# A change to a kernel

A Trainium2 kernel in raw Bass. Each change is traced through the code before it is run; then its result is given, and at the end why.

## The inputs

From the reference program:

~~~python
kernel_name = 'mk_adj_preln_d1_adj_r2_d83e45'
_drawn_inputs = setup_inputs
def setup_inputs(seed: int=0):
    np.random.seed(seed)
    _w = jnp.asarray
    def _rec_inputs():
        import jax
        import jax.numpy as jnp
        _gk = jax.random.key(seed)
        x = -0.0005207 + 1.001 * jax.random.normal(jax.random.fold_in(_gk, 1), (16, 512, 128), jnp.float32)
        _a = jax.random.bernoulli(jax.random.fold_in(_gk, 2), 0.015625, (16, 512, 512))
        _a = jnp.logical_or(_a, jnp.swapaxes(_a, -1, -2))
        _a = jnp.logical_or(_a, jnp.eye(512, dtype=bool))
        _af = _a.astype(jnp.float32)
        _af = _af * jax.random.uniform(jax.random.fold_in(_gk, 3), (16, 512, 512), jnp.float32, 0.05, 1)
        adj = _af
        return (x, adj)
    x, adj = _rec_inputs()
    def _L0_gnn_setup():
        import jax, jax.numpy as jnp
        import numpy as np
        B, N, F = (8, 512, 128)
        OUT, REL = (128, 16)
        NADJ = 7
        key = jax.random.key(seed)
        k0, k1, k2, k3, k4 = jax.random.split(key, 5)
        features = jax.random.normal(k0, (B, N, F), dtype=jnp.float32)
        A1 = jax.random.uniform(k1, (B, N, N), dtype=jnp.float32)
        A2 = jax.random.uniform(k2, (B, N, N), dtype=jnp.float32)
        W = jax.random.normal(k3, (NADJ, F + REL, OUT), dtype=jnp.float32) * 0.05
        W_edges = jnp.ones((NADJ, REL), dtype=jnp.float32)
        b = jax.random.uniform(k4, (N, OUT), dtype=jnp.float32, minval=-0.05, maxval=0.05)
        return {'features': features, 'A1': A1, 'A2': A2, 'W': W, 'W_edges': W_edges, 'b': b}
    _L0_gnn_all = _L0_gnn_setup()
    _L0_gnn_in = {k: v for k, v in _L0_gnn_all.items() if k in ('W', 'W_edges', 'b')}
    del _L0_gnn_all
    return {'x': x, 'adj': adj, 'L0_gnn_W': _L0_gnn_in['W'], 'L0_gnn_W_edges': _L0_gnn_in['W_edges'], 'L0_gnn_b': _L0_gnn_in['b']}
def setup_inputs(seed=0):
    import zlib
    import numpy as np
    out = dict(_drawn_inputs(seed))
    spreads = {'L0_gnn_W_edges': (1.0, 0.2)}
    factors = {'L0_gnn_b': 7.198}
    for name, (base, spread) in spreads.items():
        noise = np.random.default_rng([zlib.crc32(name.encode()), seed]).standard_normal(out[name].shape)
        drawn = base * np.exp(spread * noise) if base else spread * noise
        out[name] = jnp.asarray(drawn.astype(out[name].dtype))
    for name, factor in factors.items():
        out[name] = (out[name] * factor).astype(out[name].dtype)
    return out
~~~

## The kernel

This version passes the check below.

~~~python
from contextlib import ExitStack
import concourse.bass as bass
from concourse import mybir
ALU = mybir.AluOpType
ACT = mybir.ActivationFunctionType
F32 = mybir.dt.float32
F32R = mybir.dt.float32r
EPS = 1e-5
P = 128
H_RELS = (2, 5, 6)
AT_RELS = (3, 4)
A_RELS = (0, 1)
ORDER = H_RELS + AT_RELS + A_RELS
NPROD = len(ORDER)
NPB = 4
ORDER_A = A_RELS + AT_RELS
POOL_CHUNKS = 2
def gnn_kernel(nc: bass.Bass, x: bass.AP, xT: bass.AP, adj: bass.AP, adjT: bass.AP, W: bass.AP,
               W_edgesT: bass.AP, biasT: bass.AP, outT: bass.AP):
    B, N, F = x.shape
    R, FE, O = W.shape
    REL = FE - F
    C = N // P
    assert F == P and O == P and N == C * P and N <= 512 and R == NPROD and B % 2 == 0 and B >= 6
    x_dram = x.rearrange("b (c p) f -> b p c f", p=P)
    adj_dram = adj.rearrange("b (c p) m -> b p c m", p=P)
    adjT_dram = adjT.rearrange("b (c p) n -> b p c n", p=P)
    with ExitStack() as ctx:
        def sb(name, shape, dt=F32):
            return ctx.enter_context(nc.sbuf_tensor(name, shape, dt))
        def pair(name, shape, dt=F32):
            return [sb(f"{name}{i}", shape, dt) for i in range(2)]
        def bank(name):
            return ctx.enter_context(nc.psum_tensor(name, [P, 512], F32))
        def sem(name):
            return ctx.enter_context(nc.semaphore(name))
        x_sb = pair("x_sb", [P, C, F])
        xT_sb = pair("xT_sb", [P, N])
        adj_sb = pair("adj_sb", [P, C, N])
        adjT_sb = pair("adjT_sb", [P, C, N])
        norm = pair("norm", [P, C, F])
        h_hi = pair("h_hi", [P, C, F], F32R)
        h_lo = pair("h_lo", [P, C, F], F32R)
        hT_hi = pair("hT_hi", [P, N], F32R)
        hT_lo = pair("hT_lo", [P, N], F32R)
        a_hi = pair("a_hi", [P, C, N], F32R)
        a_lo = pair("a_lo", [P, C, N], F32R)
        aT_hi = pair("aT_hi", [P, C, N], F32R)
        aT_lo = pair("aT_lo", [P, C, N], F32R)
        x_bias = pair("x_bias", [P, N])
        sums = pair("sums", [P, 2, C])
        sum_parts = pair("sum_parts", [P, C, 2, 2, 2])
        sumsT = pair("sumsT", [8, N], F32R)
        best = pair("best", [P, N])
        o_sb = pair("o_sb", [P, N])
        stats = sb("stats", [P, C, 6])
        mean_var = sb("mean_var", [P, C, 2])
        var_eps = sb("var_eps", [P, C])
        std = sb("std", [P, C])
        rstd = sb("rstd", [P, C])
        wait_carrier = sb("wait_carrier", [P, 1])
        gT_hi = sb("gT_hi", [P, N], F32R)
        gT_lo = sb("gT_lo", [P, N], F32R)
        g_hi = sb("g_hi", [P, N], F32R)
        g_lo = sb("g_lo", [P, N], F32R)
        ident = sb("ident", [P, P])
        w_sb = sb("w_sb", [P, R, O])
        w_hi = sb("w_hi", [P, R, O], F32R)
        w_lo = sb("w_lo", [P, R, O], F32R)
        w_rel = sb("w_rel", [REL, R, O])
        w_edge = sb("w_edge", [REL, R])
        bias_sb = sb("bias_sb", [P, N])
        c_col = sb("c_col", [P, R])
        c_hi = sb("c_hi", [P, R], F32R)
        c_lo = sb("c_lo", [P, R])
        c_parts = sb("c_parts", [P, 4, 2, 2, 2])
        c_rows = sb("c_rows", [8, 4, O], F32R)
        bank_gT = bank("bank_gT")
        bank_g = bank("bank_g")
        bank_h = bank("bank_h")
        bank_s = bank("bank_s")
        bank_p = [bank(f"bank_p{i}") for i in range(NPB)]
        x_in = [sem(f"x_in{i}") for i in range(2)]
        xT_in = [sem(f"xT_in{i}") for i in range(2)]
        adj_in = [sem(f"adj_in{i}") for i in range(2)]
        adjT_in = [sem(f"adjT_in{i}") for i in range(2)]
        stored = [sem(f"stored{i}") for i in range(2)]
        adj0_in = [sem(f"adj0_in{c}") for c in range(C)]
        wrel_in = sem("wrel_in")
        w_in = sem("w_in")
        bias_in = sem("bias_in")
        ident_zeroed = sem("ident_zeroed")
        ident_ready = sem("ident_ready")
        w_hi_ready = sem("w_hi_ready")
        w_lo_ready = sem("w_lo_ready")
        c_psum = sem("c_psum")
        c_step = sem("c_step")
        crow_psum = sem("crow_psum")
        crow_ready = sem("crow_ready")
        stats_done = sem("stats_done")
        aggr_done = sem("aggr_done")
        vareps_ready = sem("vareps_ready")
        std_ready = sem("std_ready")
        rstd_ready = sem("rstd_ready")
        norm_ready = sem("norm_ready")
        hhi_ready = sem("hhi_ready")
        hlo_ready = sem("hlo_ready")
        xb_ready = sem("xb_ready")
        ahi_ready = sem("ahi_ready")
        alo_ready = sem("alo_ready")
        aThi_ready = sem("aThi_ready")
        aTlo_pool = sem("aTlo_pool")
        aTlo_dve = sem("aTlo_dve")
        hT_psum = sem("hT_psum")
        hThi_ready = sem("hThi_ready")
        hTlo_ready = sem("hTlo_ready")
        sumhi_ready = sem("sumhi_ready")
        sumlo_ready = sem("sumlo_ready")
        sumsT_psum = sem("sumsT_psum")
        sumsT_ready = sem("sumsT_ready")
        gT_psum = sem("gT_psum")
        gThi_ready = sem("gThi_ready")
        gTlo_ready = sem("gTlo_ready")
        g_psum = sem("g_psum")
        ghi_ready = sem("ghi_ready")
        glo_ready = sem("glo_ready")
        prod_psum = sem("prod_psum")
        best_begun = sem("best_begun")
        best_done = sem("best_done")
        out_ready = sem("out_ready")
        NBEST = NPROD - 1
        DVE_CHUNKS = C - POOL_CHUNKS
        FIRST, LAST = 2, B - 2
        def landed(b, q, skipped=0):
            return (b - q) * 8 + 16 * (1 - skipped)
        def pipeline(engine_type, step):
            for b in range(FIRST):
                step(b, b % 2, b == 0, False)
            with nc.Fori(FIRST // 2, LAST // 2, engines=[engine_type], hint_back_edge=True) as two:
                for q in range(2):
                    step(two * 2 + q, q, False, False)
            for b in range(LAST, B):
                step(b, b % 2, False, b == B - 1)
        block = ctx.enter_context(nc.Block())
        @block.sync
        def _(sp):
            def load(b, q):
                sp.wait_ge(norm_ready, b - 1)
                sp.dma_start(x_sb[q][:, :, :], x_dram[b]).then_inc(x_in[q], 16)
                sp.wait_ge(alo_ready, (b - 1) * C)
                sp.dma_start(adj_sb[q][:, :, :], adj_dram[b]).then_inc(adj_in[q], 16)
                sp.wait_ge(aTlo_pool, (b - 1) * POOL_CHUNKS)
                sp.wait_ge(aTlo_dve, (b - 1) * DVE_CHUNKS)
                sp.dma_start(adjT_sb[q][:, :, :], adjT_dram[b]).then_inc(adjT_in[q], 16)
                sp.wait_ge(xb_ready, b - 1)
                sp.dma_start(xT_sb[q][:, :], xT[b]).then_inc(xT_in[q], 16)
            def store(b, q):
                sp.wait_ge(out_ready, b + 1)
                sp.dma_start(outT[b], o_sb[q][:, :]).then_inc(stored[q], 16)
            def step(b, q, first, last):
                if not (isinstance(b, int) and b + 2 >= B):
                    load(b + 2, q)
                if not first:
                    store(b - 1, 1 - q)
            sp.dma_start(x_sb[0][:, :, :], x_dram[0]).then_inc(x_in[0], 16)
            for c in range(C):
                sp.dma_start(adj_sb[0][:, c, :], adj_dram[0][:, c, :]).then_inc(adj0_in[c], 16)
            sp.dma_start(w_sb[:, :, :], W[:, :F, :].rearrange("r f o -> f r o")).then_inc(w_in, 16)
            sp.dma_start(w_edge[:, :], W_edgesT).then_inc(wrel_in, 16)
            sp.dma_start(w_rel[:, :, :], W[:, F:, :].rearrange("r d o -> d r o")).then_inc(wrel_in, 16)
            sp.dma_start(adjT_sb[0][:, :, :], adjT_dram[0]).then_inc(adjT_in[0], 16)
            sp.dma_start(xT_sb[0][:, :], xT[0]).then_inc(xT_in[0], 16)
            sp.dma_start(bias_sb[:, :], biasT).then_inc(bias_in, 16)
            sp.dma_start(x_sb[1][:, :, :], x_dram[1]).then_inc(x_in[1], 16)
            sp.dma_start(adj_sb[1][:, :, :], adj_dram[1]).then_inc(adj_in[1], 16)
            sp.dma_start(adjT_sb[1][:, :, :], adjT_dram[1]).then_inc(adjT_in[1], 16)
            sp.dma_start(xT_sb[1][:, :], xT[1]).then_inc(xT_in[1], 16)
            pipeline(mybir.EngineType.SP, step)
            store(B - 1, (B - 1) % 2)
            for q in range(2):
                sp.wait_ge(stored[q], 16 * (B // 2))
        @block.gpsimd
        def _(pool):
            def split_adj_lo(b, q, again):
                if again:
                    pool.wait_ge(gT_psum, b - 1)
                for c in range(C):
                    pool.wait_ge(ahi_ready, b * C + c + 1)
                    nc.gpsimd.tensor_tensor(a_lo[q][:, c, :], adj_sb[q][:, c, :], a_hi[q][:, c, :].bitcast(F32),
                                            ALU.subtract).then_inc(alo_ready, 1)
            def split_adjT_lo(b, q, again):
                if again:
                    pool.wait_ge(g_psum, b - 1)
                for c in range(POOL_CHUNKS):
                    pool.wait_ge(aThi_ready, b * C + c + 1)
                    nc.gpsimd.tensor_tensor(aT_lo[q][:, c, :], adjT_sb[q][:, c, :], aT_hi[q][:, c, :].bitcast(F32),
                                            ALU.subtract).then_inc(aTlo_pool, 1)
            def add_bias(b, q, again):
                pool.wait_ge(xT_in[q], landed(b, q))
                if again:
                    pool.wait_ge(out_ready, b - 1)
                nc.gpsimd.tensor_tensor(x_bias[q][:, :], xT_sb[q][:, :], bias_sb[:, :], ALU.add).then_inc(xb_ready, 1)
            def finish(b, q, again):
                pool.wait_ge(xb_ready, b + 1)
                if again:
                    pool.wait_ge(stored[q], landed(b, q, 1))
                pool.wait_ge(best_done, (b + 1) * NBEST)
                nc.gpsimd.tensor_tensor(o_sb[q][:, :], best[q][:, :], x_bias[q][:, :], ALU.add).then_inc(out_ready, 1)
            def step(b, q, first, last):
                nb, nq, again = b + 1, 1 - q, not first
                if not first:
                    finish(b - 1, nq, not (isinstance(b, int) and b <= 2))
                if not last:
                    split_adj_lo(nb, nq, again)
                    add_bias(nb, nq, again)
                    split_adjT_lo(nb, nq, again)
            nc.gpsimd.memset(ident[:, :], 0.0).then_inc(ident_zeroed, 1)
            pool.wait_ge(ident_zeroed, 1)
            nc.gpsimd.affine_select(out=ident[:, :], in_=ident[:, :], compare_op=ALU.not_equal, fill=1.0,
                                    base=0, pattern=[[-1, P]], channel_multiplier=1).then_inc(ident_ready, 1)
            split_adj_lo(0, 0, False)
            split_adjT_lo(0, 0, False)
            pool.wait_ge(bias_in, 16)
            add_bias(0, 0, False)
            pipeline(mybir.EngineType.Pool, step)
            finish(B - 1, (B - 1) % 2, True)
        @block.scalar
        def _(act):
            def std_of(b):
                act.wait_ge(vareps_ready, b + 1)
                nc.scalar.activation(std[:, :], var_eps[:, :], ACT.Sqrt).then_inc(std_ready, 1)
            def split_adj(b, q, chunks, again):
                for c in chunks:
                    if isinstance(b, int) and b == 0:
                        act.wait_ge(adj0_in[c], 16)
                    elif c == 0:
                        act.wait_ge(adj_in[q], landed(b, q, 1 - q))
                    if again and c == 0:
                        act.wait_ge(gT_psum, b - 1)
                        act.wait_ge(sumlo_ready, b - 1)
                    nc.scalar.activation(a_hi[q][:, c, :], adj_sb[q][:, c, :], ACT.Copy,
                                         accum_out=sums[q][:, 0, c:c + 1]).then_inc(ahi_ready, 1)
            def split_adjT(b, q, again):
                act.wait_ge(adjT_in[q], landed(b, q))
                if again:
                    act.wait_ge(g_psum, b - 1)
                for c in range(C):
                    nc.scalar.activation(aT_hi[q][:, c, :], adjT_sb[q][:, c, :], ACT.Copy,
                                         accum_out=sums[q][:, 1, c:c + 1]).then_inc(aThi_ready, 1)
            def split_h(b, q, again):
                act.wait_ge(norm_ready, b + 1)
                if again:
                    act.wait_ge(g_psum, b - 1)
                nc.scalar.activation(h_hi[q][:, :, :], norm[q][:, :, :], ACT.Relu).then_inc(hhi_ready, 1)
            def split_hT(b, q, again):
                act.wait_ge(hT_psum, b + 1)
                if again:
                    act.wait_ge(prod_psum, (b - 2) * NPROD + len(H_RELS))
                nc.scalar.activation(hT_hi[q][:, :], bank_h[:, 0:N], ACT.Relu).then_inc(hThi_ready, 1)
            def split_gT(b, first):
                act.wait_ge(gT_psum, b + 1)
                if not first:
                    act.wait_ge(prod_psum, b * NPROD - len(A_RELS))
                nc.scalar.activation(gT_hi[:, :], bank_gT[:, 0:N], ACT.Copy).then_inc(gThi_ready, 1)
            def split_g(b, first):
                act.wait_ge(g_psum, b + 1)
                if not first:
                    act.wait_ge(prod_psum, b * NPROD)
                nc.scalar.activation(g_hi[:, :], bank_g[:, 0:N], ACT.Copy).then_inc(ghi_ready, 1)
            def begin_best(b, q, again):
                r = ORDER[0]
                act.wait_ge(prod_psum, b * NPROD + 1)
                if again:
                    act.wait_ge(out_ready, b - 1)
                nc.scalar.activation(best[q][:, :], bank_p[0][:, 0:N], ACT.Identity,
                                     bias=c_col[:, r:r + 1]).then_inc(best_begun, 1)
            def copy_sumsT(b, q, again):
                act.wait_ge(sumsT_psum, b + 1)
                if again:
                    act.wait_ge(prod_psum, (b - 1) * NPROD)
                nc.scalar.activation(sumsT[q][:, :], bank_s[0:8, 0:N], ACT.Copy).then_inc(sumsT_ready, 1)
            def step(b, q, first, last):
                nb, nq, again = b + 1, 1 - q, not first
                if not last:
                    split_adj(nb, nq, range(0, 3), again)
                    std_of(nb)
                split_gT(b, first)
                if not last:
                    split_h(nb, nq, again)
                    split_adj(nb, nq, range(3, C), again)
                begin_best(b, q, not (isinstance(b, int) and b < 2))
                if not last:
                    split_adjT(nb, nq, again)
                split_g(b, first)
                if first:
                    copy_sumsT(0, 0, False)
                if not last:
                    split_hT(nb, nq, again)
                    copy_sumsT(nb, nq, again)
            std_of(0)
            split_adj(0, 0, range(0, 2), False)
            split_h(0, 0, False)
            split_adj(0, 0, range(2, C), False)
            act.wait_ge(w_in, 16)
            nc.scalar.activation(w_hi[:, :, :], w_sb[:, :, :], ACT.Copy).then_inc(w_hi_ready, 1)
            split_hT(0, 0, False)
            split_adjT(0, 0, False)
            act.wait_ge(c_step, 1)
            pipeline(mybir.EngineType.Activation, step)
        @block.vector
        def _(dve):
            def layernorm(b, q, again):
                dve.wait_ge(x_in[q], landed(b, q))
                for c in range(C):
                    last = nc.vector.bn_stats(stats[:, c, :], x_sb[q][:, c, :])
                last.then_inc(stats_done, 1)
                dve.wait_ge(stats_done, b + 1)
                nc.vector.memset(wait_carrier[:, :], 0.0)
                for c in range(C):
                    last = nc.vector.bn_aggr(mean_var[:, c, :], stats[:, c, :])
                last.then_inc(aggr_done, 1)
                dve.wait_ge(aggr_done, b + 1)
                nc.vector.tensor_scalar(var_eps[:, :], mean_var[:, :, 1], EPS, None, ALU.add).then_inc(vareps_ready, 1)
                dve.wait_ge(std_ready, b + 1)
                nc.vector.reciprocal(rstd[:, :], std[:, :]).then_inc(rstd_ready, 1)
                dve.wait_ge(rstd_ready, b + 1)
                if again:
                    dve.wait_ge(hT_psum, b - 1)
                    dve.wait_ge(hhi_ready, b - 1)
                for c in range(C):
                    last = nc.vector.tensor_scalar(norm[q][:, c, :], x_sb[q][:, c, :], mean_var[:, c, 0:1],
                                                   rstd[:, c:c + 1], ALU.subtract, ALU.mult)
                last.then_inc(norm_ready, 1)
            def split_h_lo(b, q):
                dve.wait_ge(hhi_ready, b + 1)
                nc.vector.scalar_tensor_tensor(out=h_lo[q][:, :, :], in0=norm[q][:, :, :], scalar=0.0,
                                               in1=h_hi[q][:, :, :].bitcast(F32), op0=ALU.max,
                                               op1=ALU.subtract).then_inc(hlo_ready, 1)
            def split_hT_lo(b, q):
                dve.wait_ge(hThi_ready, b + 1)
                nc.vector.scalar_tensor_tensor(out=hT_lo[q][:, :], in0=bank_h[:, 0:N], scalar=0.0,
                                               in1=hT_hi[q][:, :].bitcast(F32), op0=ALU.max,
                                               op1=ALU.subtract).then_inc(hTlo_ready, 1)
            def split_adjT_lo(b, q):
                for c in range(POOL_CHUNKS, C):
                    dve.wait_ge(aThi_ready, b * C + c + 1)
                    nc.vector.tensor_tensor(aT_lo[q][:, c, :], adjT_sb[q][:, c, :], aT_hi[q][:, c, :].bitcast(F32),
                                            ALU.subtract).then_inc(aTlo_dve, 1)
            def split_gT_lo(b):
                dve.wait_ge(gThi_ready, b + 1)
                nc.vector.tensor_tensor(gT_lo[:, :], bank_gT[:, 0:N], gT_hi[:, :].bitcast(F32),
                                        ALU.subtract).then_inc(gTlo_ready, 1)
            def split_g_lo(b):
                dve.wait_ge(ghi_ready, b + 1)
                nc.vector.tensor_tensor(g_lo[:, :], bank_g[:, 0:N], g_hi[:, :].bitcast(F32),
                                        ALU.subtract).then_inc(glo_ready, 1)
            def split_sums(b, q, again):
                dve.wait_ge(ahi_ready, (b + 1) * C)
                dve.wait_ge(aThi_ready, (b + 1) * C)
                if again:
                    dve.wait_ge(sumsT_psum, b - 1)
                parts = sum_parts[q]
                s = sums[q][:, :, :].rearrange("p d c -> p c d")
                for copy in range(2):
                    last = nc.vector.tensor_copy(parts[:, :, copy, :, 0].bitcast(F32R), s)
                last.then_inc(sumhi_ready, 1)
                dve.wait_ge(sumhi_ready, b + 1)
                for copy in range(2):
                    last = nc.vector.tensor_tensor(parts[:, :, copy, :, 1], s, parts[:, :, copy, :, 0],
                                                   ALU.subtract)
                last.then_inc(sumlo_ready, 1)
            def take_best(b, q, i):
                r = ORDER[i]
                if i == 1:
                    dve.wait_ge(best_begun, b + 1)
                else:
                    dve.wait_ge(best_done, b * NBEST + i - 1)
                dve.wait_ge(prod_psum, b * NPROD + i + 1)
                if r in H_RELS:
                    op = nc.vector.scalar_tensor_tensor(out=best[q][:, :], in0=bank_p[i % NPB][:, 0:N],
                                                        scalar=c_col[:, r:r + 1], in1=best[q][:, :],
                                                        op0=ALU.add, op1=ALU.max)
                else:
                    op = nc.vector.tensor_tensor(best[q][:, :], bank_p[i % NPB][:, 0:N], best[q][:, :], ALU.max)
                op.then_inc(best_done, 1)
            def step(b, q, first, last):
                nb, nq, again = b + 1, 1 - q, not first
                if not last:
                    layernorm(nb, nq, again)
                split_gT_lo(b)
                if not last:
                    split_h_lo(nb, nq)
                take_best(b, q, 1)
                take_best(b, q, 2)
                if not last:
                    split_adjT_lo(nb, nq)
                    split_sums(nb, nq, again)
                split_g_lo(b)
                if not last:
                    split_hT_lo(nb, nq)
                for i in range(3, NPROD):
                    take_best(b, q, i)
            layernorm(0, 0, False)
            split_h_lo(0, 0)
            nc.vector.memset(c_parts[:, :, :, :, :], 0.0)
            dve.wait_ge(c_psum, 1)
            nc.vector.tensor_copy(c_col[:, :], bank_g[:, 0:R]).then_inc(c_step, 1)
            dve.wait_ge(c_step, 1)
            nc.vector.tensor_copy(c_hi[:, :], c_col[:, :]).then_inc(c_step, 1)
            dve.wait_ge(c_step, 2)
            nc.vector.tensor_tensor(c_lo[:, :], c_col[:, :], c_hi[:, :].bitcast(F32), ALU.subtract).then_inc(c_step, 1)
            dve.wait_ge(c_step, 3)
            for d, rels in enumerate((A_RELS, AT_RELS)):
                for copy, part in enumerate((c_hi[:, :].bitcast(F32), c_lo[:, :])):
                    for s in range(2):
                        last = nc.vector.tensor_copy(c_parts[:, 2 * d:2 * d + 2, copy, d, s],
                                                     part[:, rels[0]:rels[0] + 2])
            last.then_inc(c_step, 1)
            dve.wait_ge(w_hi_ready, 1)
            nc.vector.tensor_tensor(w_lo[:, :, :], w_sb[:, :, :], w_hi[:, :, :].bitcast(F32),
                                    ALU.subtract).then_inc(w_lo_ready, 1)
            split_hT_lo(0, 0)
            dve.wait_ge(crow_psum, 1)
            nc.vector.tensor_copy(c_rows[:, :, :], bank_g[0:8, :].rearrange("k (r o) -> k r o", r=4)
                                  ).then_inc(crow_ready, 1)
            split_adjT_lo(0, 0)
            split_sums(0, 0, False)
            pipeline(mybir.EngineType.DVE, step)
        @block.tensor
        def _(pe):
            def transpose_h(b, q, first):
                pe.wait_ge(norm_ready, b + 1)
                if not first:
                    pe.wait_ge(hTlo_ready, b)
                for c in range(C):
                    last = nc.tensor.transpose(bank_h[:, c * P:(c + 1) * P], norm[q][:, c, :], ident[:, :])
                last.then_inc(hT_psum, 1)
            def transpose_sums(b, q, first):
                if not first:
                    pe.wait_ge(sumsT_ready, b)
                pe.wait_ge(sumlo_ready, b + 1)
                for c in range(C):
                    last = nc.tensor.transpose(bank_s[0:8, c * P:(c + 1) * P],
                                               sum_parts[q][:, c, :, :, :].rearrange("p a b c -> p (a b c)"),
                                               ident[:, :])
                last.then_inc(sumsT_psum, 1)
            def aggregate_T(b, q, first):
                pe.wait_ge(hlo_ready, b + 1)
                if not first:
                    pe.wait_ge(gTlo_ready, b)
                for c in range(C):
                    pe.wait_ge(ahi_ready, b * C + c + 1)
                    nc.tensor.matmul(bank_gT[:, 0:N], h_hi[q][:, c, :], a_hi[q][:, c, :], start=(c == 0), stop=False)
                    nc.tensor.matmul(bank_gT[:, 0:N], h_lo[q][:, c, :], a_hi[q][:, c, :], start=False, stop=False)
                for c in range(C):
                    pe.wait_ge(alo_ready, b * C + c + 1)
                    last = nc.tensor.matmul(bank_gT[:, 0:N], h_hi[q][:, c, :], a_lo[q][:, c, :],
                                            start=False, stop=(c == C - 1))
                last.then_inc(gT_psum, 1)
            def aggregate(b, q, first):
                if not first:
                    pe.wait_ge(glo_ready, b)
                for c in range(C):
                    pe.wait_ge(aThi_ready, b * C + c + 1)
                    nc.tensor.matmul(bank_g[:, 0:N], h_hi[q][:, c, :], aT_hi[q][:, c, :], start=(c == 0), stop=False)
                    nc.tensor.matmul(bank_g[:, 0:N], h_lo[q][:, c, :], aT_hi[q][:, c, :], start=False, stop=False)
                for c in range(C):
                    if c < POOL_CHUNKS:
                        pe.wait_ge(aTlo_pool, b * POOL_CHUNKS + c + 1)
                    else:
                        pe.wait_ge(aTlo_dve, b * DVE_CHUNKS + c - POOL_CHUNKS + 1)
                    last = nc.tensor.matmul(bank_g[:, 0:N], h_hi[q][:, c, :], aT_lo[q][:, c, :],
                                            start=False, stop=(c == C - 1))
                last.then_inc(g_psum, 1)
            def product(b, q, i, first):
                r = ORDER[i]
                dst = bank_p[i % NPB][:, 0:N]
                if i == NPB:
                    pe.wait_ge(best_begun, b + 1)
                elif i > NPB:
                    pe.wait_ge(best_done, b * NBEST + i - NPB)
                elif not first:
                    pe.wait_ge(best_done, b * NBEST)
                if r in H_RELS:
                    pe.wait_ge(hTlo_ready, b + 1)
                    hi, lo = hT_hi[q], hT_lo[q]
                elif r in AT_RELS:
                    pe.wait_ge(gTlo_ready, b + 1)
                    hi, lo = gT_hi, gT_lo
                else:
                    pe.wait_ge(glo_ready, b + 1)
                    hi, lo = g_hi, g_lo
                nc.tensor.matmul(dst, w_hi[:, r, :], hi[:, :], start=True, stop=False)
                nc.tensor.matmul(dst, w_lo[:, r, :], hi[:, :], start=False, stop=False)
                last = nc.tensor.matmul(dst, w_hi[:, r, :], lo[:, :], start=False, stop=(r in H_RELS))
                if r not in H_RELS:
                    pe.wait_ge(sumsT_ready, b + 1)
                    last = nc.tensor.matmul(dst, c_rows[:, ORDER_A.index(r), :], sumsT[q][:, :],
                                            start=False, stop=True)
                last.then_inc(prod_psum, 1)
            def step(b, q, first, last):
                nb, nq = b + 1, 1 - q
                aggregate_T(b, q, first)
                if first:
                    pe.wait_ge(w_lo_ready, 1)
                for i in range(3):
                    product(b, q, i, first)
                aggregate(b, q, first)
                if first:
                    transpose_sums(0, 0, True)
                if not last:
                    transpose_h(nb, nq, False)
                product(b, q, 3, first)
                product(b, q, 4, first)
                if not last:
                    transpose_sums(nb, nq, False)
                product(b, q, 5, first)
                product(b, q, 6, first)
            pe.wait_ge(ident_ready, 1)
            transpose_h(0, 0, True)
            pe.wait_ge(wrel_in, 32)
            for r in range(R):
                last = nc.tensor.matmul(bank_g[:, r:r + 1], w_rel[:, r, :], w_edge[:, r:r + 1], start=True, stop=True)
            last.then_inc(c_psum, 1)
            pe.wait_ge(c_step, 4)
            for k in range(4):
                last = nc.tensor.transpose(bank_g[0:8, k * P:(k + 1) * P],
                                           c_parts[:, k, :, :, :].rearrange("p a b c -> p (a b c)"), ident[:, :])
            last.then_inc(crow_psum, 1)
            pe.wait_ge(crow_ready, 1)
            pipeline(mybir.EngineType.PE, step)
def kernel(x, adj, L0_gnn_W, L0_gnn_W_edges, L0_gnn_b):
    import numpy as np
    import concourse.bacc as bacc
    from concourse.bass_utils import run_bass_kernel_spmd
    batch, nodes, features = x.shape
    given = {
        "x": np.ascontiguousarray(x),
        "xT": np.ascontiguousarray(np.transpose(x, (0, 2, 1))),
        "adj": np.ascontiguousarray(adj),
        "adjT": np.ascontiguousarray(np.transpose(adj, (0, 2, 1))),
        "W": np.ascontiguousarray(L0_gnn_W),
        "W_edgesT": np.ascontiguousarray(np.transpose(L0_gnn_W_edges)),
        "biasT": np.ascontiguousarray(np.transpose(L0_gnn_b)),
    }
    nc = bacc.Bacc("TRN2", target_bir_lowering=False, num_devices=1)
    arrays, args = {}, []
    for name, a in given.items():
        arrays[f"in_{name}_dram"] = a
        args.append(nc.dram_tensor(f"in_{name}_dram", a.shape, mybir.dt.from_np(a.dtype), kind="ExternalInput").ap())
    args.append(nc.dram_tensor("out_0_dram", (batch, features, nodes), F32, kind="ExternalOutput").ap())
    gnn_kernel(nc, *args)
    r = run_bass_kernel_spmd(nc, [arrays], core_ids=[0])
    return np.ascontiguousarray(np.transpose(r.results[0]["out_0_dram"], (0, 2, 1)))
~~~

## The check

Each version is built for the chip and then run in the instruction-level simulator with its race detector on. The run must end, and the outputs must be finite and agree with the reference within bounds. A version can fail by a data race, a semaphore race, a deadlock, NaN or inf, wrong values, a read of memory that it has not written, or a refusal by the build. The simulator fills memory that was never written with NaN and refuses most reads of bytes that still belong to an earlier tile.

## Change 1, to the kernel above

~~~diff
--- before.py
+++ after.py
@@ -14,7 +14,7 @@
 NPROD = len(ORDER)
 NPB = 4
 ORDER_A = A_RELS + AT_RELS
-POOL_CHUNKS = 2
+DVE_CHUNKS = 2
 def gnn_kernel(nc: bass.Bass, x: bass.AP, xT: bass.AP, adj: bass.AP, adjT: bass.AP, W: bass.AP,
                W_edgesT: bass.AP, biasT: bass.AP, outT: bass.AP):
     B, N, F = x.shape
@@ -38,7 +38,7 @@
         xT_sb = pair("xT_sb", [P, N])
         adj_sb = pair("adj_sb", [P, C, N])
         adjT_sb = pair("adjT_sb", [P, C, N])
-        norm = pair("norm", [P, C, F])
+        h = pair("h", [P, C, F])
         h_hi = pair("h_hi", [P, C, F], F32R)
         h_lo = pair("h_lo", [P, C, F], F32R)
         hT_hi = pair("hT_hi", [P, N], F32R)
@@ -49,8 +49,8 @@
         aT_lo = pair("aT_lo", [P, C, N], F32R)
         x_bias = pair("x_bias", [P, N])
         sums = pair("sums", [P, 2, C])
-        sum_parts = pair("sum_parts", [P, C, 2, 2, 2])
-        sumsT = pair("sumsT", [8, N], F32R)
+        sum_parts = pair("sum_parts", [P, C, P // 4, 2, 2], F32R)
+        sumsT = pair("sumsT", [P, N], F32R)
         best = pair("best", [P, N])
         o_sb = pair("o_sb", [P, N])
         stats = sb("stats", [P, C, 6])
@@ -58,12 +58,14 @@
         var_eps = sb("var_eps", [P, C])
         std = sb("std", [P, C])
         rstd = sb("rstd", [P, C])
+        shift = sb("shift", [P, C])
         wait_carrier = sb("wait_carrier", [P, 1])
         gT_hi = sb("gT_hi", [P, N], F32R)
         gT_lo = sb("gT_lo", [P, N], F32R)
         g_hi = sb("g_hi", [P, N], F32R)
         g_lo = sb("g_lo", [P, N], F32R)
         ident = sb("ident", [P, P])
+        ident_r = sb("ident_r", [P, P], F32R)
         w_sb = sb("w_sb", [P, R, O])
         w_hi = sb("w_hi", [P, R, O], F32R)
         w_lo = sb("w_lo", [P, R, O], F32R)
@@ -73,8 +75,8 @@
         c_col = sb("c_col", [P, R])
         c_hi = sb("c_hi", [P, R], F32R)
         c_lo = sb("c_lo", [P, R])
-        c_parts = sb("c_parts", [P, 4, 2, 2, 2])
-        c_rows = sb("c_rows", [8, 4, O], F32R)
+        c_parts = sb("c_parts", [P, 4, P // 4, 2, 2])
+        c_rows = sb("c_rows", [P, 4, O], F32R)
         bank_gT = bank("bank_gT")
         bank_g = bank("bank_g")
         bank_h = bank("bank_h")
@@ -102,7 +104,10 @@
         vareps_ready = sem("vareps_ready")
         std_ready = sem("std_ready")
         rstd_ready = sem("rstd_ready")
-        norm_ready = sem("norm_ready")
+        shift_ready = sem("shift_ready")
+        h_ready = sem("h_ready")
+        identr_ready = sem("identr_ready")
+        parts_zeroed = sem("parts_zeroed")
         hhi_ready = sem("hhi_ready")
         hlo_ready = sem("hlo_ready")
         xb_ready = sem("xb_ready")
@@ -128,8 +133,9 @@
         best_begun = sem("best_begun")
         best_done = sem("best_done")
         out_ready = sem("out_ready")
+        last_out_ready = sem("last_out_ready")
         NBEST = NPROD - 1
-        DVE_CHUNKS = C - POOL_CHUNKS
+        POOL_CHUNKS = C - DVE_CHUNKS
         FIRST, LAST = 2, B - 2
         def landed(b, q, skipped=0):
             return (b - q) * 8 + 16 * (1 - skipped)
@@ -145,7 +151,7 @@
         @block.sync
         def _(sp):
             def load(b, q):
-                sp.wait_ge(norm_ready, b - 1)
+                sp.wait_ge(h_ready, b - 1)
                 sp.dma_start(x_sb[q][:, :, :], x_dram[b]).then_inc(x_in[q], 16)
                 sp.wait_ge(alo_ready, (b - 1) * C)
                 sp.dma_start(adj_sb[q][:, :, :], adj_dram[b]).then_inc(adj_in[q], 16)
@@ -163,11 +169,11 @@
                 if not first:
                     store(b - 1, 1 - q)
             sp.dma_start(x_sb[0][:, :, :], x_dram[0]).then_inc(x_in[0], 16)
+            sp.dma_start(w_edge[:, :], W_edgesT).then_inc(wrel_in, 16)
+            sp.dma_start(w_rel[:, :, :], W[:, F:, :].rearrange("r d o -> d r o")).then_inc(wrel_in, 16)
             for c in range(C):
                 sp.dma_start(adj_sb[0][:, c, :], adj_dram[0][:, c, :]).then_inc(adj0_in[c], 16)
             sp.dma_start(w_sb[:, :, :], W[:, :F, :].rearrange("r f o -> f r o")).then_inc(w_in, 16)
-            sp.dma_start(w_edge[:, :], W_edgesT).then_inc(wrel_in, 16)
-            sp.dma_start(w_rel[:, :, :], W[:, F:, :].rearrange("r d o -> d r o")).then_inc(wrel_in, 16)
             sp.dma_start(adjT_sb[0][:, :, :], adjT_dram[0]).then_inc(adjT_in[0], 16)
             sp.dma_start(xT_sb[0][:, :], xT[0]).then_inc(xT_in[0], 16)
             sp.dma_start(bias_sb[:, :], biasT).then_inc(bias_in, 16)
@@ -176,7 +182,8 @@
             sp.dma_start(adjT_sb[1][:, :, :], adjT_dram[1]).then_inc(adjT_in[1], 16)
             sp.dma_start(xT_sb[1][:, :], xT[1]).then_inc(xT_in[1], 16)
             pipeline(mybir.EngineType.SP, step)
-            store(B - 1, (B - 1) % 2)
+            sp.wait_ge(last_out_ready, 1)
+            sp.dma_start(outT[B - 1], o_sb[(B - 1) % 2][:, :]).then_inc(stored[(B - 1) % 2], 16)
             for q in range(2):
                 sp.wait_ge(stored[q], 16 * (B // 2))
         @block.gpsimd
@@ -191,7 +198,7 @@
             def split_adjT_lo(b, q, again):
                 if again:
                     pool.wait_ge(g_psum, b - 1)
-                for c in range(POOL_CHUNKS):
+                for c in range(DVE_CHUNKS, C):
                     pool.wait_ge(aThi_ready, b * C + c + 1)
                     nc.gpsimd.tensor_tensor(aT_lo[q][:, c, :], adjT_sb[q][:, c, :], aT_hi[q][:, c, :].bitcast(F32),
                                             ALU.subtract).then_inc(aTlo_pool, 1)
@@ -223,7 +230,6 @@
             pool.wait_ge(bias_in, 16)
             add_bias(0, 0, False)
             pipeline(mybir.EngineType.Pool, step)
-            finish(B - 1, (B - 1) % 2, True)
         @block.scalar
         def _(act):
             def std_of(b):
@@ -240,23 +246,32 @@
                         act.wait_ge(sumlo_ready, b - 1)
                     nc.scalar.activation(a_hi[q][:, c, :], adj_sb[q][:, c, :], ACT.Copy,
                                          accum_out=sums[q][:, 0, c:c + 1]).then_inc(ahi_ready, 1)
-            def split_adjT(b, q, again):
-                act.wait_ge(adjT_in[q], landed(b, q))
-                if again:
-                    act.wait_ge(g_psum, b - 1)
-                for c in range(C):
+            def split_adjT(b, q, chunks, again):
+                for c in chunks:
+                    if c == 0:
+                        act.wait_ge(adjT_in[q], landed(b, q))
+                        if again:
+                            act.wait_ge(g_psum, b - 1)
                     nc.scalar.activation(aT_hi[q][:, c, :], adjT_sb[q][:, c, :], ACT.Copy,
                                          accum_out=sums[q][:, 1, c:c + 1]).then_inc(aThi_ready, 1)
-            def split_h(b, q, again):
-                act.wait_ge(norm_ready, b + 1)
+            def make_h(b, q, again):
+                act.wait_ge(shift_ready, b + 1)
+                if again:
+                    act.wait_ge(hT_psum, b - 1)
+                    act.wait_ge(hlo_ready, b - 1)
+                for c in range(C):
+                    last = nc.scalar.activation(h[q][:, c, :], x_sb[q][:, c, :], ACT.Relu,
+                                                bias=shift[:, c:c + 1], scale=rstd[:, c:c + 1])
+                last.then_inc(h_ready, 1)
+                act.wait_ge(h_ready, b + 1)
                 if again:
                     act.wait_ge(g_psum, b - 1)
-                nc.scalar.activation(h_hi[q][:, :, :], norm[q][:, :, :], ACT.Relu).then_inc(hhi_ready, 1)
+                nc.scalar.activation(h_hi[q][:, :, :], h[q][:, :, :], ACT.Copy).then_inc(hhi_ready, 1)
             def split_hT(b, q, again):
                 act.wait_ge(hT_psum, b + 1)
                 if again:
                     act.wait_ge(prod_psum, (b - 2) * NPROD + len(H_RELS))
-                nc.scalar.activation(hT_hi[q][:, :], bank_h[:, 0:N], ACT.Relu).then_inc(hThi_ready, 1)
+                nc.scalar.activation(hT_hi[q][:, :], bank_h[:, 0:N], ACT.Copy).then_inc(hThi_ready, 1)
             def split_gT(b, first):
                 act.wait_ge(gT_psum, b + 1)
                 if not first:
@@ -278,19 +293,18 @@
                 act.wait_ge(sumsT_psum, b + 1)
                 if again:
                     act.wait_ge(prod_psum, (b - 1) * NPROD)
-                nc.scalar.activation(sumsT[q][:, :], bank_s[0:8, 0:N], ACT.Copy).then_inc(sumsT_ready, 1)
+                nc.scalar.activation(sumsT[q][:, :], bank_s[:, 0:N], ACT.Copy).then_inc(sumsT_ready, 1)
             def step(b, q, first, last):
                 nb, nq, again = b + 1, 1 - q, not first
                 if not last:
-                    split_adj(nb, nq, range(0, 3), again)
+                    split_adj(nb, nq, range(C), again)
+                    split_adjT(nb, nq, range(0, 2), again)
                     std_of(nb)
                 split_gT(b, first)
-                if not last:
-                    split_h(nb, nq, again)
-                    split_adj(nb, nq, range(3, C), again)
                 begin_best(b, q, not (isinstance(b, int) and b < 2))
                 if not last:
-                    split_adjT(nb, nq, again)
+                    make_h(nb, nq, again)
+                    split_adjT(nb, nq, range(2, C), again)
                 split_g(b, first)
                 if first:
                     copy_sumsT(0, 0, False)
@@ -298,18 +312,18 @@
                     split_hT(nb, nq, again)
                     copy_sumsT(nb, nq, again)
             std_of(0)
-            split_adj(0, 0, range(0, 2), False)
-            split_h(0, 0, False)
-            split_adj(0, 0, range(2, C), False)
+            split_adj(0, 0, range(0, 1), False)
+            make_h(0, 0, False)
+            split_adj(0, 0, range(1, C), False)
+            split_hT(0, 0, False)
             act.wait_ge(w_in, 16)
             nc.scalar.activation(w_hi[:, :, :], w_sb[:, :, :], ACT.Copy).then_inc(w_hi_ready, 1)
-            split_hT(0, 0, False)
-            split_adjT(0, 0, False)
+            split_adjT(0, 0, range(C), False)
             act.wait_ge(c_step, 1)
             pipeline(mybir.EngineType.Activation, step)
         @block.vector
         def _(dve):
-            def layernorm(b, q, again):
+            def variance(b, q):
                 dve.wait_ge(x_in[q], landed(b, q))
                 for c in range(C):
                     last = nc.vector.bn_stats(stats[:, c, :], x_sb[q][:, c, :])
@@ -321,28 +335,24 @@
                 last.then_inc(aggr_done, 1)
                 dve.wait_ge(aggr_done, b + 1)
                 nc.vector.tensor_scalar(var_eps[:, :], mean_var[:, :, 1], EPS, None, ALU.add).then_inc(vareps_ready, 1)
+            def scale_and_shift(b, first):
                 dve.wait_ge(std_ready, b + 1)
+                if not first:
+                    dve.wait_ge(h_ready, b)
                 nc.vector.reciprocal(rstd[:, :], std[:, :]).then_inc(rstd_ready, 1)
                 dve.wait_ge(rstd_ready, b + 1)
-                if again:
-                    dve.wait_ge(hT_psum, b - 1)
-                    dve.wait_ge(hhi_ready, b - 1)
-                for c in range(C):
-                    last = nc.vector.tensor_scalar(norm[q][:, c, :], x_sb[q][:, c, :], mean_var[:, c, 0:1],
-                                                   rstd[:, c:c + 1], ALU.subtract, ALU.mult)
-                last.then_inc(norm_ready, 1)
+                nc.vector.scalar_tensor_tensor(out=shift[:, :], in0=mean_var[:, :, 0], scalar=-1.0, in1=rstd[:, :],
+                                               op0=ALU.mult, op1=ALU.mult).then_inc(shift_ready, 1)
             def split_h_lo(b, q):
                 dve.wait_ge(hhi_ready, b + 1)
-                nc.vector.scalar_tensor_tensor(out=h_lo[q][:, :, :], in0=norm[q][:, :, :], scalar=0.0,
-                                               in1=h_hi[q][:, :, :].bitcast(F32), op0=ALU.max,
-                                               op1=ALU.subtract).then_inc(hlo_ready, 1)
+                nc.vector.tensor_tensor(h_lo[q][:, :, :], h[q][:, :, :], h_hi[q][:, :, :].bitcast(F32),
+                                        ALU.subtract).then_inc(hlo_ready, 1)
             def split_hT_lo(b, q):
                 dve.wait_ge(hThi_ready, b + 1)
-                nc.vector.scalar_tensor_tensor(out=hT_lo[q][:, :], in0=bank_h[:, 0:N], scalar=0.0,
-                                               in1=hT_hi[q][:, :].bitcast(F32), op0=ALU.max,
-                                               op1=ALU.subtract).then_inc(hTlo_ready, 1)
+                nc.vector.tensor_tensor(hT_lo[q][:, :], bank_h[:, 0:N], hT_hi[q][:, :].bitcast(F32),
+                                        ALU.subtract).then_inc(hTlo_ready, 1)
             def split_adjT_lo(b, q):
-                for c in range(POOL_CHUNKS, C):
+                for c in range(DVE_CHUNKS):
                     dve.wait_ge(aThi_ready, b * C + c + 1)
                     nc.vector.tensor_tensor(aT_lo[q][:, c, :], adjT_sb[q][:, c, :], aT_hi[q][:, c, :].bitcast(F32),
                                             ALU.subtract).then_inc(aTlo_dve, 1)
@@ -362,11 +372,11 @@
                 parts = sum_parts[q]
                 s = sums[q][:, :, :].rearrange("p d c -> p c d")
                 for copy in range(2):
-                    last = nc.vector.tensor_copy(parts[:, :, copy, :, 0].bitcast(F32R), s)
+                    last = nc.vector.tensor_copy(parts[:, :, copy, :, 0], s)
                 last.then_inc(sumhi_ready, 1)
                 dve.wait_ge(sumhi_ready, b + 1)
                 for copy in range(2):
-                    last = nc.vector.tensor_tensor(parts[:, :, copy, :, 1], s, parts[:, :, copy, :, 0],
+                    last = nc.vector.tensor_tensor(parts[:, :, copy, :, 1], s, parts[:, :, copy, :, 0].bitcast(F32),
                                                    ALU.subtract)
                 last.then_inc(sumlo_ready, 1)
             def take_best(b, q, i):
@@ -386,27 +396,33 @@
             def step(b, q, first, last):
                 nb, nq, again = b + 1, 1 - q, not first
                 if not last:
-                    layernorm(nb, nq, again)
+                    variance(nb, nq)
+                    split_adjT_lo(nb, nq)
+                    scale_and_shift(nb, False)
                 split_gT_lo(b)
-                if not last:
-                    split_h_lo(nb, nq)
                 take_best(b, q, 1)
                 take_best(b, q, 2)
                 if not last:
-                    split_adjT_lo(nb, nq)
+                    split_h_lo(nb, nq)
                     split_sums(nb, nq, again)
                 split_g_lo(b)
                 if not last:
                     split_hT_lo(nb, nq)
                 for i in range(3, NPROD):
                     take_best(b, q, i)
-            layernorm(0, 0, False)
-            split_h_lo(0, 0)
             nc.vector.memset(c_parts[:, :, :, :, :], 0.0)
+            for q in range(2):
+                last = nc.vector.memset(sum_parts[q][:, :, :, :, :].bitcast(F32), 0.0)
+            last.then_inc(parts_zeroed, 1)
+            dve.wait_ge(ident_ready, 1)
+            nc.vector.tensor_copy(ident_r[:, :], ident[:, :]).then_inc(identr_ready, 1)
+            variance(0, 0)
+            scale_and_shift(0, True)
             dve.wait_ge(c_psum, 1)
             nc.vector.tensor_copy(c_col[:, :], bank_g[:, 0:R]).then_inc(c_step, 1)
             dve.wait_ge(c_step, 1)
             nc.vector.tensor_copy(c_hi[:, :], c_col[:, :]).then_inc(c_step, 1)
+            split_h_lo(0, 0)
             dve.wait_ge(c_step, 2)
             nc.vector.tensor_tensor(c_lo[:, :], c_col[:, :], c_hi[:, :].bitcast(F32), ALU.subtract).then_inc(c_step, 1)
             dve.wait_ge(c_step, 3)
@@ -416,33 +432,38 @@
                         last = nc.vector.tensor_copy(c_parts[:, 2 * d:2 * d + 2, copy, d, s],
                                                      part[:, rels[0]:rels[0] + 2])
             last.then_inc(c_step, 1)
+            split_hT_lo(0, 0)
             dve.wait_ge(w_hi_ready, 1)
             nc.vector.tensor_tensor(w_lo[:, :, :], w_sb[:, :, :], w_hi[:, :, :].bitcast(F32),
                                     ALU.subtract).then_inc(w_lo_ready, 1)
-            split_hT_lo(0, 0)
             dve.wait_ge(crow_psum, 1)
-            nc.vector.tensor_copy(c_rows[:, :, :], bank_g[0:8, :].rearrange("k (r o) -> k r o", r=4)
+            nc.vector.tensor_copy(c_rows[:, :, :], bank_g[:, :].rearrange("k (r o) -> k r o", r=4)
                                   ).then_inc(crow_ready, 1)
             split_adjT_lo(0, 0)
             split_sums(0, 0, False)
             pipeline(mybir.EngineType.DVE, step)
+            dve.wait_ge(xb_ready, B)
+            dve.wait_ge(stored[(B - 1) % 2], landed(B - 1, (B - 1) % 2, 1))
+            dve.wait_ge(best_done, B * NBEST)
+            nc.vector.tensor_tensor(o_sb[(B - 1) % 2][:, :], best[(B - 1) % 2][:, :], x_bias[(B - 1) % 2][:, :],
+                                    ALU.add).then_inc(last_out_ready, 1)
         @block.tensor
         def _(pe):
             def transpose_h(b, q, first):
-                pe.wait_ge(norm_ready, b + 1)
+                pe.wait_ge(h_ready, b + 1)
                 if not first:
                     pe.wait_ge(hTlo_ready, b)
                 for c in range(C):
-                    last = nc.tensor.transpose(bank_h[:, c * P:(c + 1) * P], norm[q][:, c, :], ident[:, :])
+                    last = nc.tensor.transpose(bank_h[:, c * P:(c + 1) * P], h[q][:, c, :], ident[:, :])
                 last.then_inc(hT_psum, 1)
             def transpose_sums(b, q, first):
                 if not first:
                     pe.wait_ge(sumsT_ready, b)
                 pe.wait_ge(sumlo_ready, b + 1)
                 for c in range(C):
-                    last = nc.tensor.transpose(bank_s[0:8, c * P:(c + 1) * P],
-                                               sum_parts[q][:, c, :, :, :].rearrange("p a b c -> p (a b c)"),
-                                               ident[:, :])
+                    last = nc.tensor.matmul(bank_s[:, c * P:(c + 1) * P],
+                                            sum_parts[q][:, c, :, :, :].rearrange("p a b c -> p (a b c)"),
+                                            ident_r[:, :], start=True, stop=True)
                 last.then_inc(sumsT_psum, 1)
             def aggregate_T(b, q, first):
                 pe.wait_ge(hlo_ready, b + 1)
@@ -465,10 +486,10 @@
                     nc.tensor.matmul(bank_g[:, 0:N], h_hi[q][:, c, :], aT_hi[q][:, c, :], start=(c == 0), stop=False)
                     nc.tensor.matmul(bank_g[:, 0:N], h_lo[q][:, c, :], aT_hi[q][:, c, :], start=False, stop=False)
                 for c in range(C):
-                    if c < POOL_CHUNKS:
-                        pe.wait_ge(aTlo_pool, b * POOL_CHUNKS + c + 1)
+                    if c < DVE_CHUNKS:
+                        pe.wait_ge(aTlo_dve, b * DVE_CHUNKS + c + 1)
                     else:
-                        pe.wait_ge(aTlo_dve, b * DVE_CHUNKS + c - POOL_CHUNKS + 1)
+                        pe.wait_ge(aTlo_pool, b * POOL_CHUNKS + c - DVE_CHUNKS + 1)
                     last = nc.tensor.matmul(bank_g[:, 0:N], h_hi[q][:, c, :], aT_lo[q][:, c, :],
                                             start=False, stop=(c == C - 1))
                 last.then_inc(g_psum, 1)
@@ -502,11 +523,20 @@
                 nb, nq = b + 1, 1 - q
                 aggregate_T(b, q, first)
                 if first:
+                    pe.wait_ge(c_step, 4)
+                    for k in range(4):
+                        turn = nc.tensor.transpose(bank_g[:, k * P:(k + 1) * P],
+                                                   c_parts[:, k, :, :, :].rearrange("p a b c -> p (a b c)"),
+                                                   ident[:, :])
+                    turn.then_inc(crow_psum, 1)
                     pe.wait_ge(w_lo_ready, 1)
                 for i in range(3):
                     product(b, q, i, first)
+                if first:
+                    pe.wait_ge(crow_ready, 1)
                 aggregate(b, q, first)
                 if first:
+                    pe.wait_ge(identr_ready, 1)
                     transpose_sums(0, 0, True)
                 if not last:
                     transpose_h(nb, nq, False)
@@ -517,17 +547,11 @@
                 product(b, q, 5, first)
                 product(b, q, 6, first)
             pe.wait_ge(ident_ready, 1)
-            transpose_h(0, 0, True)
             pe.wait_ge(wrel_in, 32)
             for r in range(R):
                 last = nc.tensor.matmul(bank_g[:, r:r + 1], w_rel[:, r, :], w_edge[:, r:r + 1], start=True, stop=True)
             last.then_inc(c_psum, 1)
-            pe.wait_ge(c_step, 4)
-            for k in range(4):
-                last = nc.tensor.transpose(bank_g[0:8, k * P:(k + 1) * P],
-                                           c_parts[:, k, :, :, :].rearrange("p a b c -> p (a b c)"), ident[:, :])
-            last.then_inc(crow_psum, 1)
-            pe.wait_ge(crow_ready, 1)
+            transpose_h(0, 0, True)
             pipeline(mybir.EngineType.PE, step)
 def kernel(x, adj, L0_gnn_W, L0_gnn_W_edges, L0_gnn_b):
     import numpy as np
~~~

### Trace

1. Hunks in order.
- `POOL_CHUNKS = 2` becomes a module-level `DVE_CHUNKS = 2`, and `POOL_CHUNKS = C - DVE_CHUNKS` is local.
- `norm` becomes `h`, holding the post-Relu value.
- `sum_parts` widens to [P, C, 32, 2, 2] F32R, `sumsT` to [P, N], `c_parts` to [P, 4, 32, 2, 2], `c_rows` to [P, 4, O].
- New: `shift`, `ident_r`, and semaphores `shift_ready`, `h_ready`, `identr_ready`, `parts_zeroed`, `last_out_ready`.
- SP: loads wait on `h_ready`, the edge-weight DMAs move earlier, and the last store waits on `last_out_ready`.
- Pool: takes chunks 2 and 3 of adjT, and loses the last `finish`.
- ACT: `make_h` replaces `split_h`, `split_adjT` is cut in two, the hT split uses Copy, and sumsT copies 128 rows.
- DVE: `variance` and `scale_and_shift` replace `layernorm`, the prologue has memsets and `ident_r`, and the final add comes after the pipeline.
- PE: sums transpose through an F32R matmul, the c_rows transposes move into step 0, and `transpose_h(0)` follows the c matmuls.

2. Names and space. `POOL_CHUNKS` is assigned before any block body runs, and `DVE_CHUNKS` is never assigned inside the function, so closures resolve. With C=4 both are 2. Growth is about 10 KiB per partition: sum_parts +4, sumsT about 0, c_parts +2, ident_r 0.5. The total is six adjacency pairs at 16 KiB (96), ten 4 KiB pairs (40), and roughly 37 of the rest, near 173 KiB. That is well under the usable 208.

3. Does `make_h` read what is written? `shift = (mean * -1) * rstd`, then `Relu(x*rstd + shift)` equals Relu of the normalised x. Per-partition [P,1] scale and bias are legal ACTIVATE operands, as the Trainium skill's ScalarE page says. x_sb is reached through `x_in` on DVE, then `shift_ready`. `mean_var` is ordered by `aggr_done`, rstd by `rstd_ready`. The h to h_hi read on the same engine has `act.wait_ge(h_ready, b + 1)`.

4. Overwrites around h.
- For b=2, h[0] was read by transpose_h(0), split_h_lo(0) and the h_hi copy. `hT_psum >= 1` and `hlo_ready >= 1` cover these, the last through hhi_ready.
- h_hi[0] was read by aggregate(0): `g_psum >= 1`. h_lo[0] follows through `hhi_ready`.
- rstd and shift for batch 2 wait `h_ready >= 2`, after batch 1's ACT reads.
- std: ACT's Sqrt for batch 2 follows `vareps_ready >= 3`, which DVE posts after it waited `rstd_ready >= 2`.
- x_sb: load(b) waits `h_ready >= b-1`, and h of b-2 follows bn_stats of b-2.

5. Could the split adjT order reuse memory too soon? At ACT step b, nb=b+1, chunk 0 waits `adjT_in` and `g_psum >= b`; ACT had already waited that in split_g(b-1). Chunks 2 and 3 come later on the same engine. `sums[nq]` is guarded by `sumlo_ready >= nb-1` in split_adj, ahead of either half. PE counts: c=0,1 wait `aTlo_dve` b*2+1, b*2+2; c=2,3 wait `aTlo_pool` b*2+1, b*2+2. The two engines post exactly in those orders. SP's (b-1)*2 on both semaphores still covers every reader of adjT_sb.

6. Prologue walked for a cycle. DVE does memsets, ident_r, variance(0). ACT's Sqrt answers; DVE posts shift. ACT splits chunk 0, makes h, posts hhi. PE has done the c matmuls after `wrel_in` 32 and turns h. DVE passes c_psum, then split_h_lo(0), reaches c_step 4, split_hT_lo(0), w_lo, then waits `crow_psum`.
PE enters step 0: aggregate_T(0) needs hlo 1, ahi and alo, none of which depend on crow. It then passes c_step 4 and posts crow_psum. DVE copies c_rows, and PE's `crow_ready` wait precedes aggregate(0), the next writer of bank_g. DVE's c_col read of bank_g ended at c_step 1, before the transposes. Products 0 to 2 use h relations only, so c_rows is not needed there. No cycle appears.

7. Middle step, b=5, nb=6.
- ACT: split_adj(6), adjT chunks 0,1, std_of(6), split_gT(5), begin_best(5), make_h(6), chunks 2,3, split_g(5), split_hT(6), copy_sumsT(6).
- DVE: variance(6), adjT_lo chunks 0,1 (`aThi` 25, 26, already issued by ACT before std_of), scale_and_shift(6), split_gT_lo(5), bests 1,2, h_lo(6), sums(6), g_lo(5), hT_lo(6), bests 3 to 6.
- PE: aggregate_T(5), products 0 to 2, aggregate(5), transpose_h(6), products 3, 4, transpose_sums(6), products 5, 6.

std_of(6) waits on variance(6), which precedes every ACT-dependent wait of that DVE step. PE's transpose_h(6) needs make_h(6), which needs product 0 and shift. transpose_sums(6) needs sums(6), whose aThi of 28 comes before split_g. Product 5 needs g_lo(5), ordered after sums(6), which does not wait on PE step 5 beyond earlier work. The queues advance.

8. Are the widened rows clean? sum_parts is fully memset for both q before the DVE copies touch slots [copy 0..1]. Nobody waits on `parts_zeroed`, so is the later write ordered? Between them DVE waits `stats_done`, posted by a later DVE instruction of a strict FIFO queue, and PE reads only after `sumlo_ready`. c_parts is likewise zeroed. Transposed rows 8 to 127 are therefore zero in both c_rows and sumsT, so the K=128 product adds nothing. Row copy*4 + d*2 + s still pairs c hi/lo with sum hi/lo.

9. Is the sums matmul legal and right? Stationary is sum_parts[q][:, c] as [128,128] F32R, moving is ident_r [128,128] F32R, both F32R; the result is the transpose in fp32, 512 columns in one bank. `start=True` per column block clears bits, not data, so earlier blocks stand. ident_r is waited with `identr_ready`. The bytes at indices 2 to 31 were written as F32 zeros through `.bitcast(F32)`, then read as F32R. Zero is exact in either, so values hold. Whether the builder demands an F32R-typed writer is not shown, and the Trainium skill does not say; this remains a residual doubt.

10. PSUM neighbours. bank_s: PE waits `sumsT_ready` before overwriting, ACT waits `sumsT_psum`. bank_h: PE waits `hTlo_ready >= nb`, DVE reads after `hThi_ready`. bank_g and bank_gT keep their hi-then-lo chains. Every pair on a bank is ordered.

11. Last batch, B=16. stored[1] needs landed(15,1,1) = 14*8 = 112 = seven stores (1,3,...,13). SP issues store(13) in step 14, so DVE's final add is free. It waits `xb_ready` 16 and `best_done` 96, then posts last_out_ready. SP then raises stored[1] to 128 = 16*8. No other wait needs out_ready 16: begin_best(15) asks 14, and store(14) asks 15, posted by Pool step 15. Removing Pool's finish orphans nothing.

12. Weighing. No race, cycle or value error was found. The riskiest new access is PE's F32R read of the mostly memset sum_parts, closed by `pe.wait_ge(sumlo_ready, b + 1)` behind the DVE memset. A dtype refusal over that memset is the leading alternative. The forecast is that the version will pass.

Verdict before the run: it passes the check (chance of passing: 73 in 100).

### Result

The version passed the check.

## Why change 1 passed

A near version failed with a semaphore race:

~~~text
SemaphoreRace: DVE (I-1064) increments semaphore 158:out_ready from 15 to 16 and is not ordered after SP (I-162)'s wait for it >= 15, which can be met by Pool (I-339) (incremented it to 15) and also by this update: on hardware the wait may pass after either.
~~~

From that version to this one:

~~~diff
--- before.py
+++ after.py
@@ -134,4 +134,5 @@
         best_done = sem("best_done")
         out_ready = sem("out_ready")
+        last_out_ready = sem("last_out_ready")
         NBEST = NPROD - 1
         POOL_CHUNKS = C - DVE_CHUNKS
@@ -182,5 +183,6 @@
             sp.dma_start(xT_sb[1][:, :], xT[1]).then_inc(xT_in[1], 16)
             pipeline(mybir.EngineType.SP, step)
-            store(B - 1, (B - 1) % 2)
+            sp.wait_ge(last_out_ready, 1)
+            sp.dma_start(outT[B - 1], o_sb[(B - 1) % 2][:, :]).then_inc(stored[(B - 1) % 2], 16)
             for q in range(2):
                 sp.wait_ge(stored[q], 16 * (B // 2))
@@ -445,5 +447,5 @@
             dve.wait_ge(best_done, B * NBEST)
             nc.vector.tensor_tensor(o_sb[(B - 1) % 2][:, :], best[(B - 1) % 2][:, :], x_bias[(B - 1) % 2][:, :],
-                                    ALU.add).then_inc(out_ready, 1)
+                                    ALU.add).then_inc(last_out_ready, 1)
         @block.tensor
         def _(pe):
~~~

The easiest place to break was the hand-over of the last output. The passing kernel let Pool make every `out_ready` increment: `finish` ran for each batch, and SP's `store` waited `out_ready >= b + 1`. Change 1 removes `finish(B - 1, (B - 1) % 2, True)` from Pool and lets DVE do the final add.

In the near version that add ended in `.then_inc(out_ready, 1)`. SP's wait for `out_ready >= 15` belongs to `store(14)`, and the value 15 is meant to come from Pool's `finish(14)`. DVE's add waits for `xb_ready` 16, `stored[1]` 112 and `best_done` 96. Pool posts the sixteenth `xb_ready` in its step 14, before `finish(14)` in step 15, so none of the three places DVE after `finish(14)` or after SP's wait. The message says exactly this: the wait can be met by Pool's increment or by DVE's. Had DVE's come first, SP could have stored `o_sb[0]` before Pool filled it.

Here DVE posts `last_out_ready` and SP waits `sp.wait_ge(last_out_ready, 1)`. Each semaphore again has one incrementing engine, Pool up to 15 and DVE once. The rule comes from the message: a wait must not be satisfiable by an unordered second increment. A chip run of either version is not run.

The trace in hindsight. The forecast was right. Step 11 came nearest to the deciding point: it recounted 112, 96 and 128 correctly and showed that no wait needs `out_ready` 16. It asked only whether a wait was orphaned, and never whether two engines could meet one wait, which is what the separate semaphore prevents.

Step 2 is false in "Growth is about 10 KiB per partition": `sum_parts` adds 3840 bytes, `c_parts` 1920, `ident_r` 512 and `shift` 16, so 6288 bytes, about 6.1 KiB. Its "ten 4 KiB pairs (40)" is a miscount too: there are twelve (48), with `sum_parts` among them, and the rest is about 29 KiB. The total near 173 KiB holds.

The open doubt of step 9, F32 zeros written through `.bitcast(F32)` and read as F32R, is settled for this build and simulator.

To carry over. When the last instance of a repeated step moves to another engine, check whether its increment on the shared semaphore could satisfy an earlier wait meant for the old engine, and not only whether every wait still reaches its count.
